# A change to a kernel

A Trainium2 kernel in Tile. Each change is traced through the code before it is run; then its result is given, and at the end why.

## The inputs

The reference program's inputs, by name, type and shape:

~~~text
x: float32 [8, 512, 2048]
ctx_4096: float32 [8, 512, 2048]
mask_Bx1x4096_ff1: float32 [8, 1, 2048]
g_xattn: float32 [1]
g_ffn: float32 [1]
L0_xattn_Wq: float32 [256, 512]
L0_xattn_bq: float32 [256]
L0_xattn_Wk: float32 [256, 512]
L0_xattn_bk: float32 [256]
L0_xattn_Wv: float32 [256, 512]
L0_xattn_bv: float32 [256]
L0_xattn_Wo: float32 [512, 256]
L0_xattn_bo: float32 [512]
L0_ffn_router_weight: float32 [64, 2048]
L0_ffn_router_bias: float32 [64]
L0_ffn_expert_bias: float32 [64, 2048]
~~~

## The kernel

This version passes the check below. Parts that the changes do not touch are left out, as marked.

~~~python
import math
from contextlib import ExitStack
import concourse.bass as bass
import concourse.tile as tile
from concourse import mybir
from concourse.masks import make_identity
from concourse._compat import with_exitstack
F32 = mybir.dt.float32
BF16 = mybir.dt.bfloat16
AF = mybir.ActivationFunctionType
ALU = mybir.AluOpType
AX = mybir.AxisListType
PSUM = bass.MemoryType.PSUM
P = 128
EPS = 1e-5
NEG = -1e9
def bf16_terms(value, n):
    import ml_dtypes
    terms = []
    for _ in range(n):
# ... lines 21 to 46 left out
):
    nc = tc.nc
    B, D, S = x.shape
    DK = wqT.shape[1]
    E = eb.shape[0]
    H = 8
    DH = DK // H
    W = P
    NM = D // P
    NE = DK // P
    HR = P // DH
    CW = 512
    NCH = S // CW
    NPP = 2
    HW = NPP * W
    NH = CW // HW
    NK = S // P
    KC = CW // P
    NC = B * NCH
    NG = NC * NH
    SPB = NCH * NH
    SW = 512
    scale = 1.0 / math.sqrt(DH)
    const = ctx.enter_context(tc.tile_pool(name="const", bufs=1))
    work = ctx.enter_context(tc.tile_pool(name="work", bufs=2))
    small = ctx.enter_context(tc.tile_pool(name="small", bufs=2))
    ps_sc = ctx.enter_context(tc.tile_pool(name="ps_sc", bufs=1, space=PSUM))
    ps_tr = ctx.enter_context(tc.tile_pool(name="ps_tr", bufs=2, space=PSUM))
    ps_mm = ctx.enter_context(tc.tile_pool(name="ps_mm", bufs=2, space=PSUM))
    ctx.enter_context(tc.manual_schedule())
    def columns(ch):
        return slice((ch % NCH) * CW, (ch % NCH + 1) * CW)
    def rows_of(t, b, cs):
        return t[b, :, cs].rearrange("(m p) s -> p m s", p=P)
    raw, xn, cxs, mks, xr = {}, {}, {}, {}, {}
    def load_raw(b, i):
        m, j = i // (S // SW), i % (S // SW)
        t = work.tile([P, SW], F32, tag="raw", name=f"raw_{b}_{i}")
        nc.sync.dma_start(t, x[b, m * P : (m + 1) * P, j * SW : (j + 1) * SW])
        raw[b, i] = t
    def load_xn(ch):
        t = work.tile([P, NM, CW], F32, tag="xn", name=f"xn_{ch}")
        nc.sync.dma_start(t, rows_of(x, ch // NCH, columns(ch)))
        xn[ch] = t
    def load_cx(ch, h, queue=nc.sync):
        t = work.tile([P, NM, HW], F32, tag="cx", name=f"cx_{ch}_{h}")
        s0 = (ch % NCH) * CW + h * HW
        queue.dma_start(t, rows_of(c, ch // NCH, slice(s0, s0 + HW)))
        cxs[ch, h] = t
    def load_mask(ch):
        t = work.tile([P, CW], F32, tag="mk", name=f"mk_{ch}", bufs=3)
        nc.sync.dma_start(t, masks[ch // NCH, :, columns(ch)].to_broadcast([P, CW]))
        mks[ch] = t
    def load_xr(ch, queue=nc.sync):
        t = work.tile([P, NM, CW], F32, tag="xr", name=f"xr_{ch}", bufs=6)
        queue.dma_start(t, rows_of(x, ch // NCH, columns(ch)))
        xr[ch] = t
# ... lines 104 to 106 left out
    wo_sb = const.tile([P, NE, D], F32, name="wo_sb")
    rw_sb = const.tile([P, NK, E], F32, name="rw_sb")
    eb_sb = const.tile([2 * E, S], F32, name="eb_sb")
    bv_sb = const.tile([P, DK], F32, name="bv_sb")
    rb_sb = const.tile([P, E], F32, name="rb_sb")
# ... lines 112 to 115 left out
    for j in range(NCH):
        xr[j] = work.tile([P, NM, CW], F32, tag="xr", name=f"xr_{j}", bufs=6)
    def load_first_x(m):
        for j in range(NCH):
            queue_ = nc.sync if j < NCH // 2 else nc.scalar
# ... lines 121 to 140 left out
    def load_later_weights():
        nc.sync.dma_start(wo_sb, woT.rearrange("(t p) d -> p t d", p=P))
        nc.sync.dma_start(rw_sb, rwT.rearrange("(k p) e -> p k e", p=P))
        for i in range(2):
            nc.sync.dma_start(eb_sb[i * E : (i + 1) * E, :], eb)
    ident = const.tile([P, P], F32, name="ident")
    make_identity(nc, ident)
    ident2 = const.tile([P, E], F32, name="ident2")
    for i in range(2):
        nc.vector.tensor_copy(
            ident2[i * E : (i + 1) * E, :], ident[i * E : (i + 1) * E, i * E : (i + 1) * E]
# ... lines 152 to 158 left out
    d1, d2 = slice(0, NM // 2), slice(NM // 2, NM)
# ... lines 160 to 162 left out
    def weight_sums():
        nc.gpsimd.tensor_tensor(ws1, w21, w22, ALU.add)
# ... lines 165 to 171 left out
    tgates = const.tile([P, 2], F32, name="tgates")
    rwsum = const.tile([P, E], F32, name="rwsum")
    spare = const.tile([P, 1], F32, name="spare")
    def table_of_exps():
        nc.scalar.activation(spare, half[:, 0:1], AF.Exp)
    st1, ln1, st2, lns, nmrs = {}, {}, {}, {}, {}
    def aggregate(st, n, name, m0=0, m1=NM):
        if name not in lns:
            lns[name] = (
                small.tile([P, NM, 2], F32, tag="mv", name=f"mv{name}", bufs=4),
                small.tile([P, NM], F32, tag="var", name=f"v{name}"),
                small.tile([P, NM], F32, tag="rstd", name=f"rs{name}", bufs=4),
                small.tile([P, NM], F32, tag="newton", name=f"y{name}"),
                small.tile([P, NM], F32, tag="nmean", name=f"nmean{name}", bufs=4),
            )
        mv, v, r = lns[name][:3]
        ms = slice(m0, m1)
        for m in range(m0, m1):
            nc.vector.bn_aggr(mv[:, m, :], st[:, m, :n, :])
        nc.vector.tensor_scalar(v[:, ms], mv[:, ms, 1], EPS, None, ALU.add)
        nc.gpsimd.tensor_tensor(r[:, ms], v[:, ms], half[:, ms], ALU.pow)
    def refine(name, m0=0, m1=NM):
        mv, v, r, y, nmean = lns[name]
        ms = slice(m0, m1)
        nc.vector.tensor_tensor(y[:, ms], r[:, ms], r[:, ms], ALU.mult)
        nc.vector.tensor_tensor(y[:, ms], y[:, ms], v[:, ms], ALU.mult)
        nc.vector.tensor_scalar(y[:, ms], y[:, ms], -0.5, 1.5, ALU.mult, ALU.add)
        nc.vector.tensor_tensor(r[:, ms], r[:, ms], y[:, ms], ALU.mult)
        nc.vector.tensor_scalar(nmean[:, ms], mv[:, ms, 0], -1.0, None, ALU.mult)
        if m1 == NM:
            del lns[name]
        return nmean, r
    def statistics(b, m, piece, x_):
        if b not in st1:
            st1[b] = small.tile([P, NM, S // 512, 6], F32, tag="st1", name=f"st1_{b}")
        nc.vector.bn_stats(st1[b][:, m, piece, :], x_)
    def stats_x(b, i):
        per = S // SW
        m, j = i // per, i % per
        t = raw.pop((b, i))
        for k in range(SW // 512):
            statistics(b, m, j * (SW // 512) + k, t[:, k * 512 : (k + 1) * 512])
    def norm(ch, ms=range(NM), engines=None):
        nmean, rs = ln1[ch // NCH]
        if ch // NCH not in nmrs and not engines:
            nmr = small.tile([P, NM], F32, tag="nmr", name=f"nmr_{ch}")
            nc.vector.tensor_tensor(nmr, nmean, rs, ALU.mult)
            nmrs[ch // NCH] = nmr
        source = xr[ch] if ch < NCH else xn[ch]
        if ch not in xn:
            xn[ch] = work.tile([P, NM, CW], F32, tag="xn", name=f"xn_{ch}")
        for m in ms:
            e = engines[m % 2] if engines else nc.scalar
            if e is nc.scalar:
                e.activation(
                    xn[ch][:, m, :], source[:, m, :], AF.Identity,
                    bias=nmrs[ch // NCH][:, m : m + 1], scale=rs[:, m : m + 1],
                )
                continue
            e.tensor_scalar(
                xn[ch][:, m, :], source[:, m, :], nmean[:, m : m + 1], rs[:, m : m + 1],
                ALU.add, ALU.mult,
            )
    xts = {}
    c1, c2 = slice(0, CW // 2), slice(CW // 2, CW)
    def sums_of_x(ch, k):
        b11, b12 = xn[ch][:, d1, c1], xn[ch][:, d1, c2]
        b21, b22 = xn[ch][:, d2, c1], xn[ch][:, d2, c2]
        if k == 0:
            xts[ch] = work.tile([P, 3, NM // 2, CW // 2], F32, tag="xt", name=f"xt_{ch}", bufs=1)
        t2, t3, t4 = (xts[ch][:, i, :, :] for i in range(3))
        if k == 0:
            nc.gpsimd.tensor_tensor(t3, b22, b12, ALU.subtract)
        elif k == 1:
            nc.gpsimd.tensor_tensor(t2, t3, b11, ALU.add)
        else:
            nc.gpsimd.tensor_tensor(b12, b12, b11, ALU.subtract)
            nc.gpsimd.tensor_tensor(t4, t2, b21, ALU.subtract)
    qss, kss, vTs, m01s, mnegs = {}, {}, {}, {}, {}
    def mask(ch):
        m01 = work.tile([P, CW], F32, tag="m01", name=f"m01_{ch}", bufs=1)
        nc.vector.tensor_scalar(m01, mks[ch], 0.0, scale, ALU.is_gt, ALU.mult)
        mneg = work.tile([P, CW], BF16, tag="mneg", name=f"mneg_{ch}")
        nc.vector.tensor_scalar(mneg, m01, 0.0, None, ALU.is_equal)
        m01s[ch], mnegs[ch] = m01, mneg
    def new_queries_and_keys(ch):
        qss[ch] = work.tile([P, NE, CW], F32, tag="qs", name=f"qs_{ch}")
        kss[ch] = work.tile([P, NE, CW], F32, tag="ks", name=f"ks_{ch}")
    late = []
    def product(shape, name, r=None):
        if late:
            late.append(late.pop(0))
            r = late[0]
        if r is not None:
            return ps_sc.tile(shape, F32, tag=f"sc{r}", name=name)
        return ps_mm.tile(shape, F32, tag="mm", name=name)
    def first_queries_and_keys():
        new_queries_and_keys(0)
        parts = [(w, e, product([P, CW], f"pf_{i}_{e}", NE * i + e))
                 for i, w in enumerate((wq_sb, wk_sb)) for e in range(NE)]
        for m0 in range(0, NM, 2):
            for i, (w, e, pt) in enumerate(parts):
                for m in (m0, m0 + 1):
                    nc.tensor.matmul(
                        pt, w[:, m, e * P : (e + 1) * P], xn[0][:, m, :],
# ... lines 277 to 280 left out
                if i < NE:
                    nc.scalar.activation(
                        qss[0][:, e, :], pt, AF.Identity, bias=bq_sb[:, e : e + 1]
                    )
                else:
                    nc.vector.scalar_tensor_tensor(
                        kss[0][:, e, :], pt, bk_sb[:, e : e + 1], m01s[0], ALU.add, ALU.mult
                    )
            yield
    def queries_and_keys(ch, e, between):
        if e == 0:
            new_queries_and_keys(ch)
        es = slice(e * P, (e + 1) * P)
        x_, t_ = xn[ch], xts[ch]
        q, k = qss[ch][:, e, :], kss[ch][:, e, :]
        bq_, bk_ = bq_sb[:, e : e + 1], bk_sb[:, e : e + 1]
        s1, s5, u2, u4 = (
            work.tile([P, CW // 2], F32, tag=t, name=f"{t}_{ch}_{e}", bufs=1)
            for t in ("s1", "s5", "u2", "u4")
        )
        banks = [product([P, 2, CW // 2], f"qk_{ch}_{e}_0")]
        def block(i, w_, xb):
            out_ = banks[i // 2][:, i % 2, :]
            for j in range(NM // 2):
                nc.tensor.matmul(
                    out_, w_[:, j, es], xb[:, j, :], start=(j == 0), stop=(j == NM // 2 - 1)
                )
            return out_
        p1 = block(0, w11, x_[:, d1, c1])
# ... lines 310 to 322 stand in the diff
        u3 = work.tile([P, CW // 2], F32, tag="s1", name=f"u3_{ch}_{e}", bufs=1)
# ... lines 324 to 330 stand in the diff
        nc.vector.tensor_tensor(k, k, m01s[ch], ALU.mult)
    pvs = {}
    def values(ch, h, i, r=None):
        if (ch, h) not in pvs:
            pvs[ch, h] = product([P, NPP, DK], f"pv_{ch}_{h}", r)
        cx, pv = cxs[ch, h], pvs[ch, h]
        for m in range(NM):
            nc.tensor.matmul(
                pv[:, i, :], cx[:, m, i * W : (i + 1) * W], wv_sb[:, m, :],
                start=(m == 0), stop=(m == NM - 1),
            )
    def values_out(ch, h):
        pv = pvs.pop((ch, h))
        del cxs[ch, h]
        vT = work.tile([P, NPP, DK], F32, tag="vT", name=f"vT_{ch}_{h}", bufs=4)
        nc.vector.tensor_tensor(vT, pv, bv_sb[:, None, :].to_broadcast([P, NPP, DK]), ALU.add)
# ... lines 347 to 349 left out
    e1, e2 = slice(0, P), slice(P, DK)
    v11, v12, v21, v22 = wv_sb[:, d1, e1], wv_sb[:, d1, e2], wv_sb[:, d2, e1], wv_sb[:, d2, e2]
    def sums_of_wv():
        nc.gpsimd.tensor_tensor(wt3, v22, v12, ALU.subtract)
        nc.gpsimd.tensor_tensor(v12, v12, v11, ALU.subtract)
        nc.gpsimd.tensor_tensor(wt2, v22, v12, ALU.subtract)
        nc.gpsimd.tensor_tensor(wt4, v21, wt2, ALU.subtract)
        nc.vector.tensor_tensor(bv_sb[:, e2], bv_sb[:, e2], bv_sb[:, e1], ALU.subtract)
    css = {}
    def sums_of_c(ch):
        a11, a21, a22 = cxs[ch, 0][:, d1, :], cxs[ch, 1][:, d1, :], cxs[ch, 1][:, d2, :]
        t1, t2 = css[ch] = [
            work.tile([P, NM // 2, HW], F32, tag=f"cs{i}", name=f"cs{i}_{ch}", bufs=1)
            for i in (1, 2)
        ]
        nc.gpsimd.tensor_tensor(t1, a21, a22, ALU.add)
        nc.gpsimd.tensor_tensor(t2, t1, a11, ALU.subtract)
        nc.gpsimd.tensor_tensor(a21, a11, a21, ALU.subtract)
    def values_by_seven(ch, between, banks=range(4)):
        banks = list(banks)
        c0, c1_ = cxs[ch, 0], cxs[ch, 1]
        t1, t2 = css.pop(ch)
        vt = []
        for h in range(NH):
            vTs[ch, h] = work.tile([P, NPP, DK], F32, tag="vT", name=f"vT_{ch}_{h}", bufs=4)
            vt.append(vTs[ch, h])
        s1, s5, u2, u4 = (
            work.tile([P, NPP, P], F32, tag=t, name=f"v{t}_{ch}", bufs=1)
            for t in ("s1", "s5", "u2", "u4")
        )
        def pair(*ops):
            pv = product([P, len(ops), NPP, P], f"pv_{ch}_{len(banks)}", banks.pop(0))
            for n, (a, w_) in enumerate(ops):
# ... lines 383 to 391 left out
        nc.vector.tensor_tensor(s1, p1, bias[0], ALU.add)
        nc.vector.tensor_tensor(u2, p6, s1, ALU.add)
        nc.gpsimd.tensor_tensor(t2, c0[:, d2, :], t2, ALU.subtract)
        between(0)
        p2, p5 = pair((c0[:, d2, :], v21), (t1, v12))
        nc.vector.tensor_tensor(vt[0][:, :, e1], p2, s1, ALU.add)
        nc.vector.tensor_tensor(s5, p5, bias[1], ALU.add)
        nc.gpsimd.tensor_tensor(u4, u2, s5, ALU.add)
        between(1)
        p7, p3 = pair((c1_[:, d1, :], wt3), (t2, v22))
        u3 = work.tile([P, NPP, P], F32, tag="s1", name=f"vu3_{ch}", bufs=1)
        nc.vector.tensor_tensor(u3, p7, u2, ALU.add)
        nc.vector.tensor_tensor(vt[0][:, :, e2], p3, u4, ALU.add)
        nc.gpsimd.tensor_tensor(vt[1][:, :, e2], u3, s5, ALU.add)
        between(2)
        (p4,) = pair((c1_[:, d2, :], wt4))
        nc.vector.tensor_tensor(vt[1][:, :, e1], p4, u3, ALU.add)
        del cxs[ch, 0], cxs[ch, 1]
    pairs = {}
    def scores(g):
        ch, h = g // NH, g % NH
        sc = [ps_sc.tile([P, NPP, NE, W], F32, tag=f"sc{r}", name=f"sc_{g}_{r}") for r in range(HR)]
        rows = [slice(r * DH, (r + 1) * DH) for r in range(HR)]
# ... lines 415 to 421 left out
        for i in range(NPP):
            ws = slice(h * HW + i * W, h * HW + (i + 1) * W)
# ... lines 424 to 429 left out
        nmx = small.tile([P, HR, NPP, NE], F32, tag="nmx", name=f"nmx_{g}")
        at = [work.tile([P, H, W], F32, tag="at", name=f"at_{g}_{i}", bufs=4) for i in range(NPP)]
        rsum = small.tile([P, NPP, H], F32, tag="rsum", name=f"rsum_{g}")
        pairs[g] = {"sc": sc, "nmx": nmx, "at": at, "rsum": rsum, "atT": {}}
    def maxima(g, rs):
        p = pairs[g]
        for r in rs:
            nc.vector.tensor_reduce(p["nmx"][:, r, :, :], p["sc"][r], AX.X, ALU.max, negate=True)
    def exps(g, q):
        p = pairs[g]
        i = q // 2
        for r in (2 * (q % 2), 2 * (q % 2) + 1):
            for e in range(NE):
                h = e * HR + r
                nc.scalar.activation(
                    p["at"][i][:, h, :], p["sc"][r][:, i, e, :], AF.Exp,
                    bias=p["nmx"][:, r, i, e : e + 1], accum_out=p["rsum"][:, i, h : h + 1],
                )
    def divide(g, i, engine=None):
        p = pairs[g]
        rs = p["rsum"][:, i, :]
        nc.vector.reciprocal(rs, rs)
        (engine or nc.gpsimd).tensor_tensor(
            p["at"][i], p["at"][i], rs[:, :, None].to_broadcast([P, H, W]), ALU.mult
        )
    os_ = {}
    def turn(g, k):
        p = pairs[g]
        i, e = k // NE, k % NE
        if e == 0:
            p["atT"][i] = work.tile([P, H, W], F32, tag="atT", name=f"atT_{g}_{i}")
        pt = ps_tr.tile([P, HR, W], F32, tag="tr", name=f"pt_{g}_{k}")
        for r in range(HR):
            nc.tensor.transpose(pt[:, r, :], p["at"][i][:, e * HR + r, :], ident)
        p["pt"] = pt
    def turned(g, k):
        p = pairs[g]
        i, e = k // NE, k % NE
        nc.scalar.copy(p["atT"][i][:, e * HR : (e + 1) * HR, :], p.pop("pt"))
    def weigh(g):
        p = pairs[g]
        ch, hf = g // NH, g % NH
        if late:
            pa = product([P, NE, NPP, W], f"pa_{g}")
        else:
            pa = ps_tr.tile([P, NE, NPP, W], F32, tag="tr", name=f"pa_{g}")
        for i in range(NPP):
            for h in range(H):
                e, r = h // HR, h % HR
                nc.tensor.matmul(
                    pa[r * DH : (r + 1) * DH, e, i, :], vTs[ch, hf][:, i, h * DH : (h + 1) * DH],
                    p["atT"][i][:, h, :], start=True, stop=True,
                )
        p["pa"] = pa
    def weighed(g):
        ch, hf = g // NH, g % NH
        if hf == 0:
            tag, bufs = ("o", 1) if ch < NC - 1 else ("cx", 2)
            os_[ch] = work.tile([P, NE, CW], F32, tag=tag, name=f"o_{ch}", bufs=bufs)
        nc.scalar.copy(
            os_[ch][:, :, hf * HW : (hf + 1) * HW],
            pairs[g]["pa"].rearrange("p e i w -> p e (i w)"),
        )
        del pairs[g], vTs[ch, hf]
    x1T, lgT, pos, pls = {}, {}, {}, {}
    whole = slice(0, CW)
    halves = [slice(i * HW, (i + 1) * HW) for i in range(NH)]
# ... lines 497 to 503 stand in the diff
                po[:, cs], wo_sb[:, e, m * P : (m + 1) * P], os_[ch][:, e, cs],
# ... lines 505 to 511 stand in the diff
        (engine or nc.gpsimd).tensor_tensor(xc, t[:, cs], xc, ALU.add)
    st2n = {}
    def statistics2(ch, m, cs=whole):
        b = ch // NCH
        if b not in st2:
            st2[b] = small.tile([P, NM, NCH + 1, 6], F32, tag="st2", name=f"st2_{b}")
        n = st2n.get((b, m), 0)
        st2n[b, m] = n + 1
        nc.vector.bn_stats(st2[b][:, m, n, :], xr[ch][:, m, cs])
    def turn_x(ch, k):
        px = ps_tr.tile([P, NM, P], F32, tag="tr", name=f"px_{ch}_{k}")
        for m in range(NM):
            nc.tensor.transpose(px[:, m, :], xr[ch][:, m, k * P : (k + 1) * P], ident)
        t = work.tile([P, NM, P], F32, tag="x1T", name=f"x1T_{ch}_{k}", bufs=4)
        nc.scalar.copy(t, px)
        x1T[ch, k] = t
    def logits(ch):
        pl = product([P, D], f"pl_{ch}")
        for k in range(KC):
            rows = slice((k % 2) * E, (k % 2 + 1) * E)
            nc.tensor.matmul(
                pl[rows, :], rw_sb[:, (ch % NCH) * KC + k, :],
                x1T.pop((ch, k)).rearrange("p m d -> p (m d)"),
                start=(k < 2), stop=(k >= KC - 2),
            )
        pls[ch] = pl
    def logits_out(ch):
        b = ch // NCH
        pl = pls.pop(ch)
        if ch % NCH == 0:
            lgT[b] = work.tile([P, D], F32, tag="lgT", name=f"lgT_{b}", bufs=1)
            nc.vector.tensor_copy(lgT[b], pl)
        else:
            nc.vector.tensor_tensor(lgT[b], pl, lgT[b], ALU.add)
    experts = {}
    def gather(b):
        pg = ps_tr.tile([P, NM, E], F32, tag="tr", name=f"pg_{b}")
        t = lgT.pop(b)
        for m in range(NM):
            nc.tensor.matmul(
                pg[:, m, :], t[:, m * P : (m + 1) * P], ident2, start=True, stop=True
# ... lines 553 to 559 stand in the diff
        for m in range(NM):
            nc.vector.scalar_tensor_tensor(
                lg[:, m, :], rwsum, nmean[:, m : m + 1], lg[:, m, :], ALU.mult, ALU.add
            )
        for m in range(NM):
            nc.vector.scalar_tensor_tensor(
                lg[:, m, :], lg[:, m, :], rs[:, m : m + 1], rb_sb, ALU.mult, ALU.add
            )
        nm = small.tile([P, NM], F32, tag="nm", name=f"nm_{b}")
        nc.vector.tensor_reduce(nm, lg, AX.X, ALU.max, negate=True)
        es = small.tile([P, NM], F32, tag="es", name=f"es_{b}")
        t.update(es=es, nm=nm)
    def choose_exps(b):
        t = experts[b]
        lg, es, nm = t["lg"], t["es"], t["nm"]
        for m in range(NM):
            nc.scalar.activation(
# ... lines 577 to 602 stand in the diff
        wT = small.tile([P, NM // 2, P], F32, tag="wT", name=f"wT_{b}", bufs=1)
        pw = product([P, NM // 2, P], f"pw_{b}", None if late else 1)
        for mp in range(NM // 2):
            nc.tensor.transpose(
                pw[:, mp, :], rest[:, 2 * mp : 2 * mp + 2, :].rearrange("p m e -> p (m e)"), ident
            )
        nc.scalar.copy(wT, pw)
        t["wT"] = wT
    def scale_x(b, k, rows=range(2), engine=None):
        t = experts[b]
        j, mp = k // 2, k % 2
        for i in rows:
            m = 2 * mp + i
            xc = xr[b * NCH + j][:, m, :]
            a, d = t["a"][:, m : m + 1], t["d"][:, m : m + 1]
            if engine is nc.scalar:
# ... lines 619 to 641 stand in the diff
        )
        if mp == 1:
            del xr[ch]
    def first_statistics(m0):
        for m in (m0, m0 + 1):
            for j in range(NCH):
                statistics(0, m, j, xr[j][:, m, :])
        aggregate(st1[0], S // 512, "1_0", m0, m0 + 2)
    projections = first_queries_and_keys()
    for i in range(NPP):
        values(0, 0, i)
    load_cx(1, 0)
    load_projections()
    for i in range(NPP):
        values(0, 1, i)
    load_cx(1, 1)
# ... lines 658 to 663 left out
    ln1[0] = refine("1_0", 0, 2)
    norm(0, (0, 1), [nc.vector, nc.gpsimd])
# ... lines 666 to 670 left out
    refine("1_0", 2, NM)
    norm(0, (2, 3), [nc.vector, nc.gpsimd] * 2)
    st1.pop(0)
    mask(0)
    norm(1, (0, 1), [nc.gpsimd] * 2)
    norm(1, (2, 3))
    for k in range(3):
        sums_of_x(1, k)
    next(projections)
    weight_sums_in_place()
    nc.scalar.activation(tgates, gates, AF.Tanh)
    nc.vector.tensor_scalar_mul(bo_sb, bo_sb, tgates[:, 0:1])
    load_mask(1)
    NPIECE = NM * S // SW
    queue = [(b, i) for b in range(1, B) for i in range(NPIECE)]
    for i in range(2):
        load_raw(*queue.pop(0))
    def router_sums():
        ones = work.tile([P, P], F32, tag="u4", name="ones", bufs=1)
        nc.vector.memset(ones, 1.0)
        pr = ps_tr.tile([P, E], F32, tag="tr", name="pr")
        for k in range(NK):
            nc.tensor.matmul(pr, ones, rw_sb[:, k, :], start=(k == 0), stop=(k == NK - 1))
        nc.scalar.copy(rwsum, pr)
    LAG = 12
    PER = NPIECE // SPB
    last = NC - 1
    pieces_left = [(b, i) for b in range(1, B) for i in range(NPIECE)]
    for g in range(NG - NH):
        ch, h = g // NH, g % NH
        even = h == 0
        nxt = ch + 1
        g1 = g - 1 if g >= 1 else None
        g2 = g - 2 if g >= 2 else None
        n_pieces = [2, 2, 4, 4, 4][g] if g < 5 else PER
        pieces = [pieces_left.pop(0) for _ in range(n_pieces) if pieces_left]
        mb, mk = (g - LAG) // SPB, (g - LAG) % SPB
        steps = [mk] if mb >= 0 else []
        xch = ch - 2 if ch >= 2 else None
        pch = ch - 1 if not even and ch >= 1 else None
# ... lines 711 to 716 stand in the diff
                turned(g1, k)
# ... lines 718 to 724 stand in the diff
                    load_raw(*queue.pop(0))
            del pieces[:n]
        if even:
            if nxt > 1:
                load_mask(nxt)
            if nxt < last and nxt + 1 >= NCH:
                load_xn(nxt + 1)
            if NCH <= ch - 1:
                load_xr(ch - 1)
        elif nxt >= 2:
            for i in range(NH):
                load_cx(nxt, i)
        scores(g)
        if g2 is not None:
            weigh(g2)
# ... lines 740 to 987 stand in the diff
    "L0_xattn_Wq", "L0_xattn_bq", "L0_xattn_Wk", "L0_xattn_bk", "L0_xattn_Wv", "L0_xattn_bv",
    "L0_xattn_Wo", "L0_xattn_bo",
    "L0_ffn_router_weight", "L0_ffn_router_bias", "L0_ffn_expert_bias",
]
_OUT = ((8, 512, 2048), "float32")
def kernel(**inputs):
    import numpy as np
    import concourse.bacc as bacc
    from concourse.bass_utils import run_bass_kernel_spmd
    nc = bacc.Bacc("TRN2", target_bir_lowering=False, num_devices=1)
    arrays, args = {}, []
    for name in _INS:
        a = np.asarray(inputs[name])
        a = np.ascontiguousarray(a.T if name in _TRANSPOSED else a)
        arrays[f"in_{name}"] = a
        args.append(
# ... lines 1004 to 1013 left out
~~~

## The check

Each version is built for the chip and then run in the instruction-level simulator with its race detector on. The run must end, and the outputs must be finite and agree with the reference within bounds. A version can fail by a data race, a semaphore race, a deadlock, NaN or inf, wrong values, a read of memory that it has not written, or a refusal by the build. The simulator fills memory that was never written with NaN and refuses most reads of bytes that still belong to an earlier tile. Tile gives a tile its slot at its first write; tiles of one tag take their slots in the order in which the code first writes them, while other ready work may be reordered; a deadlock over slots is found when the kernel is built. The race detector takes semaphore waits and drains, with what follows from them, as order. Queue order serves between TensorE's matmuls and transposes, except in the row-tile case below; on another engine it does not order a compute instruction's write after an earlier compute instruction's read, whatever the distance. It also counts as data races, when nothing orders them, two engines on one PSUM bank and 32-partition quadrant, reads included; two matmuls from different row tiles of one tiling mode into one bank and quadrant; and two Pool instructions in which different Q7 cores both read or both write the same 16 partitions, the cores being counted from each operand's start partition. A wait on an engine's compute instruction covers its earlier compute instructions. Most reads of SBUF or PSUM bytes last written under another tensor's name are refused, padding included.

## Change 1, to the kernel above

~~~diff
--- before.py
+++ after.py
@@ -310,13 +310,14 @@
         p6 = block(1, ws2, t_[:, 0, :, :])
         nc.vector.tensor_copy(s1, p1)
         nc.vector.tensor_tensor(u2, p6, s1, ALU.add)
+        between(0)
         banks.append(product([P, 2, CW // 2], f"qk_{ch}_{e}_1"))
         p2 = block(2, w12, x_[:, d2, c1])
         p5 = block(3, ws1, x_[:, d1, c2])
         nc.vector.scalar_tensor_tensor(k[:, c1], p2, bk_, s1, ALU.add, ALU.add)
         nc.vector.tensor_copy(s5, p5)
         nc.gpsimd.tensor_tensor(u4, u2, s5, ALU.add)
-        between(0)
+        between(1)
         banks.append(product([P, 2, CW // 2], f"qk_{ch}_{e}_2"))
         p7 = block(4, w21, t_[:, 1, :, :])
         p3 = block(5, ws4, x_[:, d2, c2])
@@ -324,7 +325,7 @@
         nc.vector.scalar_tensor_tensor(u3, p7, bq_, u2, ALU.add, ALU.add)
         nc.gpsimd.tensor_tensor(q[:, c2], u3, s5, ALU.add)
         nc.vector.scalar_tensor_tensor(k[:, c2], p3, bk_, u4, ALU.add, ALU.add)
-        between(1)
+        between(2)
         banks.append(product([P, 2, CW // 2], f"qk_{ch}_{e}_3"))
         p4 = block(6, w22, t_[:, 2, :, :])
         nc.vector.tensor_tensor(q[:, c1], p4, u3, ALU.add)
@@ -497,7 +498,7 @@
     def gelu(ch, cs=whole):
         o = os_[ch][:, :, cs]
         nc.scalar.activation(o, o, AF.Gelu)
-    def attend(ch, m, cs=whole, r=None, engine=None):
+    def attend(ch, m, cs=whole, r=None, engine=None, tag=("x1T", 4)):
         po = product([P, CW], f"po_{ch}_{m}_{cs.start}", r)
         for e in range(NE):
             nc.tensor.matmul(
@@ -505,7 +506,7 @@
                 start=(e == 0), stop=(e == NE - 1),
             )
         xc = xr[ch][:, m, cs]
-        t = work.tile([P, CW], F32, tag="x1T", name=f"t_{ch}_{m}_{cs.start}", bufs=4)
+        t = work.tile([P, CW], F32, tag=tag[0], name=f"t_{ch}_{m}_{cs.start}", bufs=tag[1])
         nc.vector.scalar_tensor_tensor(
             t[:, cs], po[:, cs], bo_sb[:, m : m + 1], mks[ch][:, cs], ALU.add, ALU.mult
         )
@@ -553,7 +554,7 @@
             )
         lg = small.tile([P, NM, E], F32, tag="lg", name=f"lg_{b}", bufs=1)
         nc.scalar.copy(lg, pg)
-        experts[b]["lg"] = lg
+        experts.setdefault(b, {})["lg"] = lg
     def choose(b):
         t = experts[b]
         lg, rs, nmean = t["lg"], t["rs"], t["nmean"]
@@ -577,26 +578,33 @@
                 lg[:, m, :], lg[:, m, :], AF.Exp, bias=nm[:, m : m + 1],
                 accum_out=es[:, m : m + 1],
             )
-    def select(b):
+    def select_eight(b):
         t = experts[b]
         lg, es = t["lg"], t["es"]
         nc.vector.reciprocal(es, es)
         nc.vector.tensor_tensor(lg, lg, es[:, :, None].to_broadcast([P, NM, E]), ALU.mult)
         top = small.tile([P, NM, 8], F32, tag="top", name=f"top_{b}")
-        rest = small.tile([P, NM, E], F32, tag="rest", name=f"rest_{b}", bufs=1)
         for m in range(NM):
             nc.vector.max(top[:, m, :], lg[:, m, :])
+        t["top"] = top
+    def select_rest(b):
+        t = experts[b]
+        lg, top = t["lg"], t["top"]
+        rest = small.tile([P, NM, E], F32, tag="rest", name=f"rest_{b}", bufs=1)
         for m in range(NM):
             nc.vector.match_replace(rest[:, m, :], top[:, m, :], lg[:, m, :], 0.0)
         nc.vector.tensor_tensor(rest, lg, rest, ALU.subtract)
+        t["rest"] = rest
+    def select_shares(b):
+        t = experts[b]
         a = small.tile([P, NM], F32, tag="xa", name=f"xa_{b}")
         d = small.tile([P, NM], F32, tag="xd", name=f"xd_{b}")
-        nc.vector.tensor_reduce(a, top, AX.X, ALU.add)
+        nc.vector.tensor_reduce(a, t["top"], AX.X, ALU.add)
         nc.vector.tensor_tensor(a, a, t["rs"], ALU.mult)
         nc.vector.tensor_scalar_mul(a, a, tgates[:, 1:2])
         nc.vector.tensor_tensor(d, a, t["nmean"], ALU.mult)
         nc.vector.tensor_scalar(a, a, 1.0, None, ALU.add)
-        t.update(a=a, d=d, rest=rest)
+        t.update(a=a, d=d)
     def turn_weights(b):
         t = experts[b]
         rest = t.pop("rest")
@@ -619,23 +627,26 @@
                 nc.scalar.activation(xc, xc, AF.Identity, bias=d, scale=a)
             else:
                 (engine or nc.gpsimd).tensor_scalar(xc, xc, a, d, ALU.mult, ALU.add)
-    def mix(b, k, engines=(nc.vector,) * 2):
+    held = {}
+    def mix(b, k, hold=False):
         t = experts[b]
         j, mp = k // 2, k % 2
-        ch, js = b * NCH + j, slice(j * CW, (j + 1) * CW)
+        js = slice(j * CW, (j + 1) * CW)
         pb = []
         for i in range(2):
             rows = slice(i * E, (i + 1) * E)
             pt = product([P, CW], f"pb_{b}_{k}_{i}")
             nc.tensor.matmul(pt, t["wT"][rows, mp, :], eb_sb[rows, js], start=True, stop=True)
             pb.append(pt)
-        for i in range(2):
+        held[b, k] = pb
+        if not hold:
+            added(b, k)
+    def added(b, k):
+        j, mp = k // 2, k % 2
+        ch = b * NCH + j
+        for i, pt in enumerate(held.pop((b, k))):
             xc = xr[ch][:, 2 * mp + i, :]
-            add = pb[i]
-            if engines[i] is nc.gpsimd:
-                add = work.tile([P, CW], F32, tag="x1T", name=f"pbs_{b}_{k}", bufs=4)
-                nc.scalar.copy(add, pb[i])
-            engines[i].tensor_tensor(xc, add, xc, ALU.add)
+            nc.vector.tensor_tensor(xc, pt, xc, ALU.add)
         nc.sync.dma_start(
             rows_of(out, b, columns(ch))[:, 2 * mp : 2 * mp + 2, :],
             xr[ch][:, 2 * mp : 2 * mp + 2, :],
@@ -711,6 +722,8 @@
         vch = ch if even and ch >= 2 else None
         b4 = ch // NCH - 1
         fin = g % SPB if b4 >= 0 else None
+        b1 = b4 + 2 if not even and g % SPB == 5 and b4 + 2 < B else None
+        nch = nxt + 1 if nxt < last else None
         def turn_(k):
             if g1 is not None:
                 turn(g1, k)
@@ -718,7 +731,7 @@
         def turn_x_(k):
             if xch is not None:
                 turn_x(xch, k)
-        def read_x(n):
+        def read_x(n=1):
             for b, i in pieces[:n]:
                 stats_x(b, i)
                 if queue:
@@ -740,248 +753,243 @@
             weighed(g2)
         maxima(g, (0, 1))
         maxima(g, (2, 3))
-        if len(pieces) > PER:
-            read_x(len(pieces) - PER)
+        read_x(max(0, len(pieces) - PER))
         exps(g, 0)
         if even:
             turn_(0)
-            turn_(1)
             exps(g, 1)
             exps(g, 2)
-            if vch is not None:
-                sums_of_c(vch)
-            if fin != 4:
-                for k in steps:
-                    scale_x(mb, k)
+            if fin == 4:
+                select_eight(b4)
         else:
             exps(g, 1)
             if xch is not None:
                 logits(xch)
                 logits_out(xch)
-                if fin != 3:
-                    for m in range(NM):
-                        statistics2(xch, m)
+                statistics2(xch, 0)
+            for k in steps:
+                scale_x(mb, k)
+            divide(g, 0)
+            if xch is not None:
+                for m in range(1, NM):
+                    statistics2(xch, m)
             turn_(0)
             exps(g, 2)
             exps(g, 3)
-            if fin == 5 and b4 + 2 < B:
-                aggregate(st1.pop(b4 + 2), S // 512, f"1_{b4 + 2}")
-            if g == 5:
-                aggregate(st1.pop(1), S // 512, "1_1")
-            for k in steps:
-                scale_x(mb, k)
-            divide(g, 0)
+            if fin == 3:
+                aggregate(st2.pop(b4), NCH, f"2_{b4}")
+            if b1 is not None:
+                aggregate(st1.pop(b1), S // 512, f"1_{b1}")
         def between(i):
-            if even and i == 0:
-                turn_x_(0)
-                exps(g, 3)
-                mask(nxt)
-            elif even:
-                turn_x_(1)
-            elif i == 0:
+            if even:
+                if i == 0:
+                    turn_(1)
+                    divide(g, 0)
+                    if fin == 4:
+                        select_rest(b4)
+                elif i == 1:
+                    turn_x_(0)
+                    exps(g, 3)
+                    mask(nxt)
+                    if fin == 4:
+                        select_shares(b4)
+                elif i == 2:
+                    turn_x_(1)
+                    divide(g, 1)
+            elif i == 1:
                 turn_(1)
                 if fin == 3:
                     gather(b4)
                 if pch is not None:
                     gelu(pch)
-            else:
+                divide(g, 1)
+            elif i == 2:
                 turn_(2)
+                if fin == 3:
+                    nmean, rs = refine(f"2_{b4}")
+                    experts[b4].update(nmean=nmean, rs=rs)
+                if b1 is not None:
+                    ln1[b1] = refine(f"1_{b1}")
         queries_and_keys(nxt, h, between)
-        if even:
-            divide(g, 0)
-        if fin == 5 and b4 + 2 < B:
-            ln1[b4 + 2] = refine(f"1_{b4 + 2}")
-        if g == 5:
-            ln1[1] = refine("1_1")
-        if fin == 3:
-            choose(b4)
-        if not even:
-            divide(g, 1)
-            if nxt < last:
-                if (nxt + 1) % NCH == 0:
-                    norm(nxt + 1)
-                sums_of_x(nxt + 1, 0)
-        if fin == 4:
-            select(b4)
         if even:
             def between_values(i):
                 if i == 0:
                     turn_(2)
-                    if nxt < last and (nxt + 1) % NCH:
-                        norm(nxt + 1, (0, 1))
+                    if nch is not None and nch % NCH:
+                        norm(nch, (0, 1))
                 elif i == 1:
                     turn_x_(2)
+                    if fin == 4:
+                        turn_weights(b4)
+                    for k in steps:
+                        scale_x(mb, k)
                 else:
                     turn_x_(3)
+                if i < 2:
+                    read_x()
             if vch is not None:
                 values_by_seven(vch, between_values)
             else:
                 for i in range(3):
                     between_values(i)
-            divide(g, 1)
-            if fin == 2:
-                for m in range(NM):
-                    statistics2(xch, m)
-                aggregate(st2.pop(b4), NCH, f"2_{b4}")
-            if fin == 4:
-                turn_weights(b4)
             turn_(3)
-            if nxt < last and (nxt + 1) % NCH:
-                norm(nxt + 1, (2, 3))
-            read_x(len(pieces))
-            if fin == 4:
-                for k in steps:
-                    scale_x(mb, k)
-            if fin == 2:
-                nmean, rs = refine(f"2_{b4}")
-                experts[b4] = {"nmean": nmean, "rs": rs}
+            if nch is not None and nch % NCH:
+                norm(nch, (2, 3))
+            for k in steps:
+                mix(mb, k)
         else:
             turn_(3)
             if pch is not None:
                 table_of_exps()
             if fin == 3:
+                choose(b4)
                 choose_exps(b4)
             if g == 1:
                 for i in range(NPP):
                     values(1, 1, i, 0)
                 values_out(1, 1)
+            if nch is not None:
+                if nch % NCH == 0:
+                    norm(nch)
+                for i in range(3):
+                    sums_of_x(nch, i)
+            if nxt >= 2:
+                sums_of_c(nxt)
+            if g == 1:
+                router_sums()
+                nc.gpsimd.tensor_scalar_mul(wo_sb, wo_sb, tgates[:, 0:1])
+            if g == 3:
+                nc.gpsimd.tensor_scalar_mul(eb_sb, eb_sb, tgates[:, 1:2])
+                sums_of_wv()
+            for k in steps:
+                mix(mb, k)
+            if pch is not None:
+                for m in range(NM):
+                    attend(pch, m, r=m if m < 2 else None)
+                    read_x()
+                del os_[pch], mks[pch]
             read_x(len(pieces))
-            if nxt < last:
-                sums_of_x(nxt + 1, 1)
-                sums_of_x(nxt + 1, 2)
-        if g == 1:
-            router_sums()
-            nc.gpsimd.tensor_scalar_mul(wo_sb, wo_sb, tgates[:, 0:1])
-        if g == 3:
-            nc.gpsimd.tensor_scalar_mul(eb_sb, eb_sb, tgates[:, 1:2])
-            sums_of_wv()
-        for k in steps:
-            mix(mb, k)
-        if pch is not None:
-            for m in range(NM):
-                attend(pch, m, r=m if m < 2 else None)
-            del os_[pch], mks[pch]
     z, b, h0 = last, B - 1, NG - NH
+    g = h0 + 1
     load_xr(z - 1)
-    for k in (2, 3):
-        scale_x(b - 1, k)
-    sums_of_c(z)
     scores(h0)
     weigh(h0 - 2)
     weighed(h0 - 2)
     maxima(h0, (0, 1))
     maxima(h0, (2, 3))
+    for k in (2, 3):
+        scale_x(b - 1, k)
     exps(h0, 0)
-    for k in (0, 1):
-        turn(h0 - 1, k)
-        turned(h0 - 1, k)
+    turn(h0 - 1, 0)
+    turned(h0 - 1, 0)
     exps(h0, 1)
     exps(h0, 2)
-    turn_x(z - 2, 0)
-    mix(b - 1, 2)
-    turn_x(z - 2, 1)
-    mix(b - 1, 3)
-    load_xr(z)
-    divide(h0, 0)
-    exps(h0, 3)
-    for k in (2, 3):
-        turn(h0 - 1, k)
-        turned(h0 - 1, k)
-        turn_x(z - 2, k)
-    def at_half(i):
-        if i != 1:
-            return
-        g = h0 + 1
-        scores(g)
-        weigh(g - 2)
-        weighed(g - 2)
-        maxima(g, (0, 1))
-        maxima(g, (2, 3))
-        exps(g, 0)
-        exps(g, 1)
-    values_by_seven(z, at_half, banks=[None] * 4)
-    g = h0 + 1
-    divide(h0, 1)
+    def between_last(i):
+        if i == 0:
+            turn(h0 - 1, 1)
+            turned(h0 - 1, 1)
+            turn_x(z - 2, 0)
+            exps(h0, 3)
+            mix(b - 1, 2)
+            divide(h0, 0)
+        elif i == 1:
+            for k in (2, 3):
+                turn(h0 - 1, k)
+                turned(h0 - 1, k)
+            mix(b - 1, 3)
+            load_xr(z)
+            divide(h0, 1)
+            scores(g)
+            weigh(g - 2)
+            weighed(g - 2)
+            maxima(g, (0, 1))
+            maxima(g, (2, 3))
+            gelu(z - 1)
+        else:
+            turn_x(z - 2, 1)
+    values_by_seven(z, between_last, banks=[None] * 4)
+    turn_x(z - 2, 2)
+    table_of_exps()
+    exps(g, 0)
+    turn_x(z - 2, 3)
+    for m in (0, 1):
+        attend(z - 1, m)
+    turn(g - 1, 0)
+    turned(g - 1, 0)
+    exps(g, 1)
+    divide(g, 0)
+    turn(g - 1, 1)
+    turned(g - 1, 1)
     logits(z - 2)
     logits_out(z - 2)
-    for k in (0, 1):
-        turn(g - 1, k)
-        turned(g - 1, k)
     exps(g, 2)
-    divide(g, 0)
-    for k in (2, 3):
-        turn(g - 1, k)
-        turned(g - 1, k)
+    for m in (2, 3):
+        attend(z - 1, m)
+    turn(g - 1, 2)
+    turned(g - 1, 2)
     exps(g, 3)
-    gelu(z - 1)
-    divide(g, 1, nc.vector)
+    turn(g - 1, 3)
+    turned(g - 1, 3)
     weigh(g - 1)
     weighed(g - 1)
-    for m in range(NM):
-        statistics2(z - 2, m)
+    divide(g, 1, nc.vector)
     late += [0, 1, 2, 3, None, None]
-    for k in (0, 1):
+    for k in range(KC):
+        turn_x(z - 1, k)
         turn(g, k)
         turned(g, k)
-    for m in (0, 1):
-        attend(z - 1, m)
-    for k in (2, 3):
-        turn(g, k)
-        turned(g, k)
+        statistics2(z - 2, k)
     weigh(g)
     weighed(g)
     gelu(z)
-    for m in (2, 3):
-        attend(z - 1, m)
     table_of_exps()
-    attend(z, 0, engine=nc.vector)
-    attend(z, 1, engine=nc.vector)
-    for m in range(NM):
-        statistics2(z - 1, m)
-    for k in (0, 1):
-        turn_x(z - 1, k)
-    attend(z, 2, engine=nc.vector)
-    for k in (2, 3):
-        turn_x(z - 1, k)
-    attend(z, 3, engine=nc.vector)
+    logits(z - 1)
+    logits_out(z - 1)
+    for k in (4, 5, 6, 7):
+        scale_x(b - 1, k)
     xz = work.tile([P, KC, NM, P], F32, tag="xn", name="xz")
     def turn_last(m):
         px = ps_tr.tile([P, KC, P], F32, tag="tr", name=f"px_{z}_m{m}")
         for k in range(KC):
             nc.tensor.transpose(px[:, k, :], xr[z][:, m, k * P : (k + 1) * P], ident)
         nc.scalar.copy(xz[:, :, m, :], px)
-    for m in (0, 1):
-        turn_last(m)
-        statistics2(z, m)
-    logits(z - 1)
-    logits_out(z - 1)
-    for m in (2, 3):
-        turn_last(m)
-        statistics2(z, m)
+        if m < NM - 1:
+            statistics2(z, m)
+    for m in range(NM):
+        attend(z, m, engine=nc.vector, tag=("raw", 2))
+        statistics2(z - 1, m)
+        if m >= 2:
+            turn_last(m - 2)
+    turn_last(2)
+    turn_last(3)
+    mix(b - 1, 4, hold=True)
+    statistics2(z, 3)
+    aggregate(st2.pop(b), NCH, f"2_{b}")
     for k in range(KC):
         x1T[z, k] = xz[:, k, :, :]
-    aggregate(st2.pop(b), NCH, f"2_{b}")
     logits(z)
     logits_out(z)
-    for k in (4, 5, 6, 7):
-        scale_x(b - 1, k)
     nmean, rs = refine(f"2_{b}")
     experts[b] = {"nmean": nmean, "rs": rs}
+    mix(b - 1, 5, hold=True)
     gather(b)
+    added(b - 1, 4)
     choose(b)
-    for k in (4, 5):
-        mix(b - 1, k)
     choose_exps(b)
-    select(b)
-    for k in (6, 7):
-        mix(b - 1, k)
+    added(b - 1, 5)
+    mix(b - 1, 6, hold=True)
+    mix(b - 1, 7, hold=True)
+    select_eight(b)
+    select_rest(b)
     turn_weights(b)
-    by_vector, by_gpsimd = ((0, 0),), ((1, 0), (2, 0), (3, 0), (4, 0), (5, 0), (6, 0))
+    select_shares(b)
     for k in range(2 * NCH):
-        for i in range(2):
-            scale_x(b, k, (i,), nc.vector if (k, i) in by_vector
-                    else nc.gpsimd if (k, i) in by_gpsimd else nc.scalar)
-        mix(b, k, (nc.vector, nc.gpsimd if 2 <= k <= 5 else nc.vector))
+        scale_x(b, k, (0,), nc.scalar)
+        scale_x(b, k, (1,))
+    added(b - 1, 6)
+    added(b - 1, 7)
+    for k in range(2 * NCH):
+        mix(b, k)
 _TRANSPOSED = ["L0_xattn_Wq", "L0_xattn_Wk", "L0_xattn_Wv", "L0_xattn_Wo", "L0_ffn_router_weight"]
 _INS = [
     "x", "ctx_4096", "mask_Bx1x4096_ff1", "g_xattn", "g_ffn",
~~~

### Trace

1. The hunks in order.
   - `queries_and_keys`: three `between` calls instead of two, the first after `u2`. Bank tags are unchanged ("mm", two slots).
   - `attend`: the tag of `t` becomes a parameter, default `("x1T", 4)`.
   - `gather`: `setdefault`.
   - `select`: split into `select_eight`, `select_rest` and `select_shares`. Tiles `top`, `rest`, `xa`, `xd`.
   - `mix`: split with `held` and `added`. The gpsimd branch goes.
   - Main loop: `b1`, `nch`, `read_x(n=1)`, and a reordering of statistics, divides, sums, mixes and attends.
   - Tail: reordered, with `between_last`, `attend(z, ..., tag=("raw", 2))`, held mixes, and a new order of `late` products.

2. Constants. S = 2048 and CW = 512 give NCH = 4. HW = 256, NH = 2, SPB = 8. D = 512 gives NM = 4; KC = 4, NC = 32, NG = 64. In the tail z = 31, b = 7, h0 = 62, g = 63.

3. `queries_and_keys`. Does the early `between(0)` strand a bank? The first bank is read by `s1` and `u2` before it, and even `between(0)` takes only a "tr" tile, copied out by `turned`. Even `between(1)` runs `exps(g, 3)`, before `values_by_seven` takes sc0 to sc3. Closed.

4. Is `experts[b4]` complete before `choose`? At g % 8 == 3 the chunk is `xch = ch - 2`, the last of batch b4. `statistics2(xch, 0)`, then m = 1 to 3, then `aggregate(st2.pop(b4), ...)` come before the matrix work; `gather` in `between(1)` makes the entry, `refine` in `between(2)` updates it, and `choose` follows. Names and rows are all written first.

5. First-norm statistics. Pieces: g = 0 to 4 take 2, 2, 4, 4, 4 = 16. At g = 4 `read_x(2)` plus two single calls in `between_values` consume all four. At g = 5 `b1 = 1`, and `st1[1]` holds 16 pieces. Later batches get 8 × 2 = 16, for example g = 5 to 12 before g = 13. `ln1[b1]` is refined in `between(2)`, before `norm(nch)` with nch % 4 == 0. Closed.

6. The selection at fin == 4. `select_eight` comes before the matrix work, `select_rest` in `between(0)`, `select_shares` in `between(1)`, `turn_weights` in `between_values(1)`, then `scale_x(mb, 0)`. At g = 12 mb = 0 and b4 = 0, so `a` and `d` exist. `pw` takes sc1 after the second pair, whose two products were read by Vector beforehand. `wT` (one slot) was last read by `mix` with mk = 7 at g % 8 == 3. Closed.

7. `sums_of_c(nxt)` at odd g runs for nxt = 31 at g = 61 also, so `css.pop(31)` in the tail finds its tiles, although the tail's own call is removed. `router_sums` and the scaling of `wo_sb` at g = 1 still precede the first `attend` at g = 3.

8. Tail, xr slots. `load_xr(31)` takes the slot of chunk 25, whose last access is `mix(6, 3)`; that call precedes it. `gelu(z - 1)` follows `weighed` of groups 60 and 61, both halves of `os_[30]`. Closed.

9. Tail, the "x1T" tag with four slots. `turn_x` allocates `t = work.tile([P, NM, P], F32, tag="x1T", ..., bufs=4)`. The calls `turn_x(z - 2, 0)` in `between_last(0)`, `turn_x(z - 2, 1)` in `between_last(2)`, then `turn_x(z - 2, 2)` and `turn_x(z - 2, 3)` make four tiles: x1T_29_0 to x1T_29_3. Their reader is `logits(z - 2)`, through `x1T.pop((ch, k))`. Every slot of the tag stays taken until its matmuls run.

10. What lies between? The code writes `turn_x(z - 2, 3)`, then `for m in (0, 1): attend(z - 1, m)`, then two turns, `exps(g, 1)` and `divide(g, 0)`, and only then `logits(z - 2)`. `attend` is called with the default tag, so t_30_0 and t_30_1 are the fifth and sixth "x1T" tiles. The first write of t_30_0, the Vector `scalar_tensor_tensor(t[:, cs], po[:, cs], ...)`, must wait for the slot of x1T_29_0, that is, for a matmul of `logits(29)`.

11. Can `logits(29)` run meanwhile? If it had a free bank, Vector would only stall. `product` at this point: `late += [0, 1, 2, 3, None, None]` stands further down, after `weighed(g - 1)`, so `late` is empty, and `r` is None both in `attend` and in `logits`. All three tiles therefore come from `ps_mm.tile(shape, F32, tag="mm")`, with `bufs=2`. The order of first writes is po_30_0, po_30_1, pl_29.

12. Slots of "mm": po_30_0 and po_30_1 occupy both. Each is released after its reader, the same `scalar_tensor_tensor` that writes t_30_0 or t_30_1. pl_29 needs the slot of po_30_0. The cycle is: pl_29 waits for the read of po_30_0; that instruction waits for an x1T slot; that slot waits for the matmuls of `logits(29)`, which write pl_29.

13. Could reordering open it? Tiles of a tag are first written in code order, so pl_29 cannot pass the two po tiles and t_30_0 cannot pass x1T_29_3. Even one po released would need a t slot first. No engine order matters; the cycle stands on slots alone. The loop body avoids this shape, as there `logits(xch)` precedes the attends, and the removed tail also wrote `logits(z - 2)` before `attend(z - 1, m)`.

14. Remaining tail, briefly. The later attends of z use tag "raw", two slots of [P, 512], whose loaded tiles have been consumed. With `late` the products rotate: pa sc1, logits(30) sc2, four attends sc3, mm, mm, sc0, mix 4 sc1 and sc2, logits(31) sc3, mix 5 mm and mm, mix 6 sc0 and sc1 after `added(6, 4)`, mix 7 sc2 and sc3, pw mm. Each earlier holder is read before its slot is wanted. No second fault.

15. Weighing. The slot cycle of steps 9 to 13 is present on every schedule and is met at the build, before any value or race can be observed. No other fault was found that would come sooner. The forecast is a deadlock over the "x1T" and "mm" slots.

Verdict before the run: it deadlocks (chance of passing: 4 in 100).

### Result

The version deadlocked.

~~~text
DeadlockException: Deadlock detected!
Tile t_30_0_0_14127 (needed by I-14128, InstTensorScalarPtr from kernel.py::510) is waiting for a slot of tag 'x1T' of pool 'work' (bufs=4); all of that tag's slots are held by x1T_29_0_13977, x1T_29_1_14097, x1T_29_2_14110, x1T_29_3_14122.
Tile pl_29_14155 (needed by I-14156, InstMatmult from kernel.py::533) is waiting for a slot of tag 'mm' of pool 'ps_mm' (bufs=2); all of that tag's slots are held by po_30_0_0_14124, po_30_1_0_14130.
If the tiles on a line above must be live at the same time, raise bufs= for their tag or give some of them another tag.
  line 1018, in kernel: with tile.TileContext(nc) as tc:
~~~

## Trying a fix

Steps 9 to 13 found this fault: t_30_0 lacks one of the four x1T slots held by x1T_29_0 to x1T_29_3, and pl_29 lacks one of the two mm slots held by po_30_0 and po_30_1. The repair writes pl_29 before both po tiles.

~~~diff
--- before.py
+++ after.py
@@ -913,4 +913,6 @@
     exps(g, 0)
     turn_x(z - 2, 3)
+    logits(z - 2)
+    logits_out(z - 2)
     for m in (0, 1):
         attend(z - 1, m)
@@ -921,6 +923,4 @@
     turn(g - 1, 1)
     turned(g - 1, 1)
-    logits(z - 2)
-    logits_out(z - 2)
     exps(g, 2)
     for m in (2, 3):
~~~

With `logits(z - 2)` right after the fourth turn, pl_29 takes an mm slot that `values_by_seven` has finished with, and its matmuls free all four x1T slots for t_30_0 to t_30_3. Those are read before `turn_x(z - 1, k)` wants slots. No tile is added and no space grows. The build stopped before the rest of the tail, so a hidden race or deadlock there is the main risk; a recount of its rotating products found none. Chance of passing: 85 in 100.

The patched version passed the check.

The run confirms that placing `logits(z - 2)` and `logits_out(z - 2)` ahead of the first attends cures the slot cycle, and that the rest of the tail passes the check; the patched version was not run on a chip. The patch gives up one part of the change, the two attends, the two turns, `exps(g, 1)` and `divide(g, 0)` before those logits. Moving the attend loop below `logits_out(z - 2)` would break the same cycle, but was not run.

## Why change 1 failed

The rule is in the message, the pool sizes and the section on the check: a tile waits until a slot of its tag is released, and tiles of one tag are first written in code order. A release that itself needs a slot of another tag therefore never comes when all slots of that tag are held by tiles whose own release waits for it. Before the change, the tail's order protected these lines: the logits emptied their tag before any attend of the next chunk asked for a slot.

On a chip. The build stops while the instructions are being ordered, so no program exists and nothing reaches a chip.

The trace in hindsight. The forecast was right, and by the true cause: steps 9 to 12 name the tags, the slot counts and the holders that decide the result, and step 13 rightly rules out reordering.

The patched version keeps the rest of the tail, the attends of z on tag "raw" and the held mixes included. Its pass bears out "No second fault" in step 14. The rotation counted there is untouched by the patch, since both moved calls stand before `late` is filled.

To carry over. When consumers are moved between a set of allocations and the call that frees them, list for each tag the tiles held at that point, and check whether the instruction that frees one tag's slot itself needs a slot of another tag, all of whose holders wait for the first.
